# Second attention layer: layer norm moved from VectorE to ScalarE, PSUM banks 5 to 7 reassigned, and the PE and DVE schedules re-staggered over one extra trip

A Trainium2 kernel in raw Bass, reviewed for correctness before it was run.

## The reference

~~~python
import numpy as np
import jax
import jax.numpy as jnp
def _softmax(x, axis=-1):
    return jax.nn.softmax(x, axis=axis)
def _gelu(x):
    return jax.nn.gelu(x, approximate=True)
def _silu(x):
    return jax.nn.silu(x)
def _sigmoid(x):
    return jax.nn.sigmoid(x)
def _layernorm(x, axis=-1, eps=1e-05):
    m = jnp.mean(x, axis=axis, keepdims=True)
    v = jnp.var(x, axis=axis, keepdims=True)
    return (x - m) / jnp.sqrt(v + eps)
def _scatter_add(tgt, idx, src, axis=0):
    return tgt.at[idx].add(src)
def _segment_sum(src, seg, n):
    return jax.ops.segment_sum(src, seg, n)
kernel_name = 'mk_hybrid_d1_jaxref_r8_0af0e0'
def setup_inputs(seed: int=0):
    np.random.seed(seed)
    _w = jnp.asarray
    def _L0_attn_a_setup():
        import jax, jax.numpy as jnp
        import numpy as np
        key = jax.random.key(seed)
        ks = jax.random.split(key, 8)
        B, L, DIM, INNER = (4, 512, 128, 64)
        return {'x': jax.random.normal(ks[0], (B, L, DIM), dtype=jnp.float32), 'w_a': jax.random.normal(ks[1], (2 * INNER, DIM), dtype=jnp.float32) * DIM ** (-0.5), 'w_x': jax.random.normal(ks[2], (2 * INNER, DIM), dtype=jnp.float32) * DIM ** (-0.5), 'w_out': jax.random.normal(ks[3], (DIM, INNER), dtype=jnp.float32) * INNER ** (-0.5), 'mat_v_real': jax.random.normal(ks[4], (INNER, INNER), dtype=jnp.float32), 'mat_v_imag': jax.random.normal(ks[5], (INNER, INNER), dtype=jnp.float32), 'last_hidden_real': jax.random.normal(ks[6], (INNER,), dtype=jnp.float32), 'last_hidden_imag': jax.random.normal(ks[7], (INNER,), dtype=jnp.float32)}
    _L0_attn_a_in = _L0_attn_a_setup()
    def _L0_attn_b_setup():
        import jax, jax.numpy as jnp
        import numpy as np
        B, L, E, H = (2, 512, 128, 16)
        D = E // H
        CHUNK = 32
        def _linear_attention(x, W_qkv, W_out):
            Bz, Lz, Ez = x.shape
            scale = D ** (-0.5)
            qkv = x @ W_qkv.T
            qkv = qkv.reshape(Bz, Lz, 3, H, D).transpose(2, 0, 3, 1, 4)
            q, k, v = (qkv[0], qkv[1], qkv[2])
            q = (jax.nn.elu(q) + 1.0) * scale
            k = jax.nn.elu(k) + 1.0
            nc = Lz // CHUNK
            def to_chunks(t):
                return t.reshape(Bz, H, nc, CHUNK, D).transpose(2, 0, 1, 3, 4)
            qc, kc, vc = (to_chunks(q), to_chunks(k), to_chunks(v))
            causal = jnp.tril(jnp.ones((CHUNK, CHUNK), dtype=x.dtype))
            def step(carry, inp):
                S, Z = carry
                qi, ki, vi = inp
                attn = jnp.einsum('bhld,bhmd->bhlm', qi, ki) * causal
                num = jnp.einsum('bhlm,bhme->bhle', attn, vi) + jnp.einsum('bhld,bhde->bhle', qi, S)
                den = attn.sum(-1) + jnp.einsum('bhld,bhd->bhl', qi, Z)
                S = S + jnp.einsum('bhmd,bhme->bhde', ki, vi)
                Z = Z + ki.sum(axis=2)
                return ((S, Z), (num, den))
            S0 = jnp.zeros((Bz, H, D, D), dtype=x.dtype)
            Z0 = jnp.zeros((Bz, H, D), dtype=x.dtype)
            _, (num, den) = jax.lax.scan(step, (S0, Z0), (qc, kc, vc))
            num = num.transpose(1, 2, 0, 3, 4).reshape(Bz, H, Lz, D)
            den = den.transpose(1, 2, 0, 3).reshape(Bz, H, Lz)
            den = jnp.maximum(den, 1e-06)
            out = num / den[..., None]
            out = out.transpose(0, 2, 1, 3).reshape(Bz, Lz, Ez)
            return out @ W_out.T
        key = jax.random.key(seed)
        k1, k2, k3 = jax.random.split(key, 3)
        x = jax.random.normal(k1, (B, L, E), dtype=jnp.float32)
        W_qkv = jax.random.normal(k2, (3 * E, E), dtype=jnp.float32) * 0.02
        W_out = jax.random.normal(k3, (E, E), dtype=jnp.float32) * 0.02
        return {'x': x, 'W_qkv': W_qkv, 'W_out': W_out}
    _L0_attn_b_in = _L0_attn_b_setup()
    def _L0_ffn_setup():
        import jax, jax.numpy as jnp
        import numpy as np
        import math
        B, L, D = (4, 512, 128)
        F = 512
        E = 16
        CAP_FACTOR = 1.0
        EPS = 1e-05
        key = jax.random.key(seed)
        ks = jax.random.split(key, 8)
        std = 0.02
        return {'x': jax.random.normal(ks[0], (B, L, D), dtype=jnp.float32), 'norm_weight': jnp.ones((D,), dtype=jnp.float32), 'router_weight': jax.random.normal(ks[1], (E, D), dtype=jnp.float32) * std, 'router_bias': jnp.zeros((E,), dtype=jnp.float32), 'fc1_weight': jax.random.normal(ks[2], (E, F, D), dtype=jnp.float32) * std, 'fc1_bias': jnp.zeros((E, F), dtype=jnp.float32), 'fc2_weight': jax.random.normal(ks[3], (E, D, F), dtype=jnp.float32) * std, 'fc2_bias': jnp.zeros((E, D), dtype=jnp.float32)}
    _L0_ffn_in = _L0_ffn_setup()
    _d = {'L0_attn_a_x': _L0_attn_a_in['x'], 'L0_attn_a_w_a': _L0_attn_a_in['w_a'], 'L0_attn_a_w_x': _L0_attn_a_in['w_x'], 'L0_attn_a_w_out': _L0_attn_a_in['w_out'], 'L0_attn_a_mat_v_real': _L0_attn_a_in['mat_v_real'], 'L0_attn_a_mat_v_imag': _L0_attn_a_in['mat_v_imag'], 'L0_attn_a_last_hidden_real': _L0_attn_a_in['last_hidden_real'], 'L0_attn_a_last_hidden_imag': _L0_attn_a_in['last_hidden_imag'], 'L0_attn_b_W_qkv': _L0_attn_b_in['W_qkv'], 'L0_attn_b_W_out': _L0_attn_b_in['W_out'], 'L0_ffn_norm_weight': _L0_ffn_in['norm_weight'], 'L0_ffn_router_weight': _L0_ffn_in['router_weight'], 'L0_ffn_router_bias': _L0_ffn_in['router_bias'], 'L0_ffn_fc1_weight': _L0_ffn_in['fc1_weight'], 'L0_ffn_fc1_bias': _L0_ffn_in['fc1_bias'], 'L0_ffn_fc2_weight': _L0_ffn_in['fc2_weight'], 'L0_ffn_fc2_bias': _L0_ffn_in['fc2_bias']}
    _x0 = _d['L0_attn_a_x']
    _d['L0_attn_a_x'] = jax.random.normal(jax.random.fold_in(jax.random.key(seed), 1), (2, 2048, 128), dtype=_x0.dtype)
    del _x0
    return _d
def reference(L0_attn_a_x, L0_attn_a_w_a, L0_attn_a_w_x, L0_attn_a_w_out, L0_attn_a_mat_v_real, L0_attn_a_mat_v_imag, L0_attn_a_last_hidden_real, L0_attn_a_last_hidden_imag, L0_attn_b_W_qkv, L0_attn_b_W_out, L0_ffn_norm_weight, L0_ffn_router_weight, L0_ffn_router_bias, L0_ffn_fc1_weight, L0_ffn_fc1_bias, L0_ffn_fc2_weight, L0_ffn_fc2_bias):
    def _L0_attn_a_ref(x, w_a, w_x, w_out, mat_v_real, mat_v_imag, last_hidden_real, last_hidden_imag):
        import jax, jax.numpy as jnp
        import numpy as np
        b, l, dim = x.shape
        inner = mat_v_real.shape[0]
        V = jax.lax.complex(mat_v_real, mat_v_imag)
        Vinv = jnp.linalg.inv(V)
        h0 = jax.lax.complex(last_hidden_real, last_hidden_imag)
        xf = x.astype(jnp.float32)
        a2 = (xf @ w_a.T).reshape(b, l, inner, 2)
        a_mag2 = a2[..., 0] ** 2 + a2[..., 1] ** 2
        a = jax.lax.complex(a2[..., 0], a2[..., 1]) * (jax.lax.rsqrt(a_mag2) * jax.nn.sigmoid(jnp.log(a_mag2)))
        x2 = (xf @ w_x.T).reshape(b, l, inner, 2)
        x_mag2 = x2[..., 0] ** 2 + x2[..., 1] ** 2
        xc = jax.lax.complex(x2[..., 0], x2[..., 1]) * (jax.lax.rsqrt(x_mag2) * x_mag2)
        x_roll = jnp.concatenate([jnp.broadcast_to(h0, (b, 1, inner)), xc[:, :-1]], axis=1)
        u = jnp.einsum('mn,bln->blm', Vinv, x_roll)
        def combine(c1, c2):
            a1, b1 = c1
            a2_, b2 = c2
            return (a2_ * a1, a2_ * b1 + b2)
        _, s = jax.lax.associative_scan(combine, (a, a * u), axis=1)
        h = jnp.einsum('mn,bln->blm', V, s) + xc
        return (h.real @ w_out.T).astype(x.dtype)
    def _L0_attn_b_ref(x, W_qkv, W_out):
        import jax, jax.numpy as jnp
        import numpy as np
        B, L, E, H = (2, 512, 128, 16)
        D = E // H
        CHUNK = 32
        def _linear_attention(x, W_qkv, W_out):
            Bz, Lz, Ez = x.shape
            scale = D ** (-0.5)
            qkv = x @ W_qkv.T
            qkv = qkv.reshape(Bz, Lz, 3, H, D).transpose(2, 0, 3, 1, 4)
            q, k, v = (qkv[0], qkv[1], qkv[2])
            q = (jax.nn.elu(q) + 1.0) * scale
            k = jax.nn.elu(k) + 1.0
            nc = Lz // CHUNK
            def to_chunks(t):
                return t.reshape(Bz, H, nc, CHUNK, D).transpose(2, 0, 1, 3, 4)
            qc, kc, vc = (to_chunks(q), to_chunks(k), to_chunks(v))
            causal = jnp.tril(jnp.ones((CHUNK, CHUNK), dtype=x.dtype))
            def step(carry, inp):
                S, Z = carry
                qi, ki, vi = inp
                attn = jnp.einsum('bhld,bhmd->bhlm', qi, ki) * causal
                num = jnp.einsum('bhlm,bhme->bhle', attn, vi) + jnp.einsum('bhld,bhde->bhle', qi, S)
                den = attn.sum(-1) + jnp.einsum('bhld,bhd->bhl', qi, Z)
                S = S + jnp.einsum('bhmd,bhme->bhde', ki, vi)
                Z = Z + ki.sum(axis=2)
                return ((S, Z), (num, den))
            S0 = jnp.zeros((Bz, H, D, D), dtype=x.dtype)
            Z0 = jnp.zeros((Bz, H, D), dtype=x.dtype)
            _, (num, den) = jax.lax.scan(step, (S0, Z0), (qc, kc, vc))
            num = num.transpose(1, 2, 0, 3, 4).reshape(Bz, H, Lz, D)
            den = den.transpose(1, 2, 0, 3).reshape(Bz, H, Lz)
            den = jnp.maximum(den, 1e-06)
            out = num / den[..., None]
            out = out.transpose(0, 2, 1, 3).reshape(Bz, Lz, Ez)
            return out @ W_out.T
        return _linear_attention(x, W_qkv, W_out)
    def _L0_ffn_ref(x, norm_weight, router_weight, router_bias, fc1_weight, fc1_bias, fc2_weight, fc2_bias):
        import jax, jax.numpy as jnp
        import numpy as np
        import math
        B, L, D = (4, 512, 128)
        F = 512
        E = 16
        CAP_FACTOR = 1.0
        EPS = 1e-05
        b, l, d = x.shape
        n_tokens = b * l
        n_experts = router_weight.shape[0]
        capacity = max(1, math.ceil(CAP_FACTOR * n_tokens / n_experts))
        top_k = min(capacity, n_tokens)
        xf = x.reshape(n_tokens, d)
        rms = jnp.sqrt(jnp.mean(xf * xf, axis=-1, keepdims=True) + EPS)
        xn = xf / rms * norm_weight
        logits = xn @ router_weight.T + router_bias
        probs = jax.nn.softmax(logits, axis=-1)
        _, idx = jax.lax.top_k(logits.T, top_k)
        xe = xn[idx]
        h = jnp.einsum('ecd,efd->ecf', xe, fc1_weight) + fc1_bias[:, None, :]
        h = jax.nn.gelu(h, approximate=False)
        y = jnp.einsum('ecf,edf->ecd', h, fc2_weight) + fc2_bias[:, None, :]
        gates = jnp.take_along_axis(probs.T, idx, axis=1)
        flat_idx = idx.reshape(-1)
        contrib = (y * gates[:, :, None]).reshape(-1, d)
        output = jnp.zeros((n_tokens, d), dtype=x.dtype).at[flat_idx].add(contrib)
        gate_sums = jnp.zeros((n_tokens, 1), dtype=x.dtype).at[flat_idx].add(gates.reshape(-1, 1))
        assigned = gate_sums > 0
        output = jnp.where(assigned, output / jnp.where(assigned, gate_sums, 1.0), output)
        return output.reshape(b, l, d)
    x = L0_attn_a_x
    x = x + _L0_attn_a_ref(_layernorm(x, axis=-1), L0_attn_a_w_a, L0_attn_a_w_x, L0_attn_a_w_out, L0_attn_a_mat_v_real, L0_attn_a_mat_v_imag, L0_attn_a_last_hidden_real, L0_attn_a_last_hidden_imag)
    x = x + _L0_ffn_ref(_layernorm(x, axis=-1), L0_ffn_norm_weight, L0_ffn_router_weight, L0_ffn_router_bias, L0_ffn_fc1_weight, L0_ffn_fc1_bias, L0_ffn_fc2_weight, L0_ffn_fc2_bias)
    x = x + _L0_attn_b_ref(_layernorm(x, axis=-1), L0_attn_b_W_qkv, L0_attn_b_W_out)
    x = x + _L0_ffn_ref(_layernorm(x, axis=-1), L0_ffn_norm_weight, L0_ffn_router_weight, L0_ffn_router_bias, L0_ffn_fc1_weight, L0_ffn_fc1_bias, L0_ffn_fc2_weight, L0_ffn_fc2_bias)
    return x
_drawn_inputs = setup_inputs
def setup_inputs(seed=0):
    import zlib
    import numpy as np
    out = dict(_drawn_inputs(seed))
    spreads = {'L0_ffn_norm_weight': (1.0, 0.6),
     'L0_ffn_router_bias': (0.0, 0.8),
     'L0_ffn_fc1_bias': (0.0, 0.8),
     'L0_ffn_fc2_bias': (0.0, 0.8)}
    factors = {'L0_attn_a_last_hidden_real': 8.0,
     'L0_attn_a_last_hidden_imag': 8.0,
     'L0_attn_b_W_qkv': 8.0,
     'L0_attn_b_W_out': 8.0,
     'L0_ffn_router_weight': 5.319,
     'L0_ffn_fc1_weight': 8.0,
     'L0_ffn_fc2_weight': 8.0}
    for name, (base, spread) in spreads.items():
        noise = np.random.default_rng([zlib.crc32(name.encode()), seed]).standard_normal(out[name].shape)
        drawn = base * np.exp(spread * noise) if base else spread * noise
        out[name] = jnp.asarray(drawn.astype(out[name].dtype))
    for name, factor in factors.items():
        out[name] = (out[name] * factor).astype(out[name].dtype)
    return out
~~~

## The kernel before

This version passed the check below.

Parts that the change does not touch are left out, as marked.

~~~python
from contextlib import ExitStack
import concourse.bass as bass
from concourse import mybir
F32 = mybir.dt.float32
BF16 = mybir.dt.bfloat16
F16 = mybir.dt.float16
I32 = mybir.dt.int32
U32 = mybir.dt.uint32
ALU = mybir.AluOpType
ACT = mybir.ActivationFunctionType
AX = mybir.AxisListType
P = 128
EPS = 1e-5
class Count:
    def __init__(self, engine, sem):
        self.engine, self.sem, self.n = engine, sem, 0
    def did(self, instruction):
        instruction.then_inc(self.sem, 1)
        self.n += 1
    def settle(self):
        self.engine.wait_ge(self.sem, self.n)
    def step(self, instruction):
        self.did(instruction)
        self.settle()
def build(nc, x, wa, wx, wo, vr, vi, vrT, viT, h0r, h0i, wqkvT, woutT, nw, rwT, rb, f1T, f1b, f2T, f2b, out):
    NB, LT, D = x.shape
    INNER = vr.shape[0]
    NTOK = NB * LT
    NT = NTOK // P
    TPG = 4
    NG = NT // TPG
    GW = TPG * P
    NK = LT // GW
    LEVELS = LT.bit_length() - 1
    NE = rwT.shape[1]
    NF = f1T.shape[2]
    FT = NF // P
    CAP = NTOK // NE
    TW = D + NE
    AW = D + 1
    NCH = P // NE
    tab = [nc.dram_tensor(f"tab{f}", [NTOK, TW], F32).ap() for f in range(2)]
    acc = [[nc.dram_tensor(f"acc{f}{i}", [NTOK, AW], F32).ap() for i in range(2)] for f in range(2)]
    cntd = [nc.dram_tensor(f"cntd{f}", [P, GW], F32).ap() for f in range(2)]
    with ExitStack() as ctx:
        def sb(name, shape, dt=F32):
            return ctx.enter_context(nc.sbuf_tensor(name, shape, dt))
        def sem(name):
            return ctx.enter_context(nc.semaphore(name))
        ps = ctx.enter_context(nc.psum_tensor("ps", [P, 8, GW], F32))
# ... lines 51 to 61 left out
        VV = sb("VV", [INNER, 4, INNER])
        RT = sb("RT", [P, P])
        Rm = sb("Rm", [P, P])
        XX = sb("XX", [P, 2, P])
        Zm = sb("Zm", [P, P])
        aI = sb("aI", [P, 2, P])
        BD = sb("BD", [P, 3, P])
# ... lines 69 to 76 left out
        SS = carve(2 * LT).rearrange("p (c t) -> p c t", c=2)
        XC = carve(2 * (LT + 1)).rearrange("p (c t) -> p c t", c=2)
# ... lines 79 to 83 left out
        MB = tbf[:, 3600:3600 + 3 * 2 * D].rearrange("p (i b d) -> p i b d", i=3, b=NB)
# ... lines 85 to 107 left out
        L = carve(GW)
# ... lines 109 to 118 left out
        RX = 4
        XE = carve(RX * 2 * TW).rearrange("p (r h w) -> p r h w", r=RX, h=2)
# ... lines 121 to 125 left out
        HD = 8
        NH = D // HD
        wqkv = sb("wqkv", [P, 3, P])
        wou = sb("wou", [P, D])
        sel = sb("sel", [P, 2, 32])
        off[0] = 0
        qn, kn, Zs, Zc, On = (carve(2 * GW).rearrange("p (r t) -> p r t", r=2) for _ in range(5))
        KV = carve(3 * GW).rearrange("p (r t) -> p r t", r=3)
        ST = carve(2 * HD * GW).rearrange("p (r i t) -> p r i t", r=2, i=HD)
        exq, exk = carve(GW), carve(GW)
        rden = carve(TPG * NH)
        rd = carve(2 * GW).rearrange("p (r t e h) -> p r t e h", r=2, t=TPG, h=NH)
        WV = carve(HD * P).rearrange("p (i h a) -> p i h a", i=HD, h=NH)
        assert off[0] <= 18440
        RS = tbf[:, HD * GW:(HD + 1) * GW]
        QS = tbf[:, 0:HD * GW].rearrange("p (i t) -> p i t", i=HD)
        wb_in = sem("wb_in")
        q_prod, q_neg, q_exp, q_ready = (sem(n) for n in ("q_prod", "q_neg", "q_exp", "q_ready"))
        k_prod, k_neg, k_exp, k_ready = (sem(n) for n in ("k_prod", "k_neg", "k_exp", "k_ready"))
        v_prod, v_used, state_ready, z_ready = (sem(n) for n in ("v_prod", "v_used", "state_ready", "z_ready"))
        qz_ready, qs_ready, den_prod, rden_ready = (sem(n) for n in ("qz_ready", "qs_ready", "den_prod", "rden_ready"))
        wv_ready, rd_ready, rs_ready, rep_prod, num_prod, on_ready = (sem(n) for n in ("wv_ready", "rd_ready", "rs_ready", "rep_prod", "num_prod", "on_ready"))
        fin_prod, x3_ready = sem("fin_prod"), sem("x3_ready")
        wf_in = [sem(f"wf_in{q}") for q in range(4)]
        router_in, b2_in, fb_in = sem("router_in"), sem("b2_in"), sem("fb_in")
        zeroed, tab_stored, cnt_stored, seg_in = sem("zeroed"), sem("tab_stored"), sem("cnt_stored"), sem("seg_in")
        xe_in = [sem(f"xe_in{r}") for r in range(RX)]
        scattered = [sem(f"scattered{i}") for i in range(2)]
        acc_in = [sem(f"acc_in{g}") for g in range(NG)]
        logit_prod, logit_T, logit_ready, exp_in, exped, tab_ready = (sem(n) for n in ("logit_prod", "logit_T", "logit_ready", "exp_in", "exped", "tab_ready"))
        counted, totalled = sem("counted"), sem("totalled")
        cand_ready, cnt_ready, seg16, seg_diff, onehot, slots_ready, idx_ready = (
            sem(n) for n in ("cand_ready", "cnt_ready", "seg16", "seg_diff", "onehot", "slots_ready", "idx_ready"))
        xe_T, xeT_ready, h_prod, h_ready, y_prod, y_ready, x_ready = (
            sem(n) for n in ("xe_T", "xeT_ready", "h_prod", "h_ready", "y_prod", "y_ready", "x_ready"))
        NR = 32
        BITS = 10
        NCOUNT = NR + 2
# ... lines 164 to 169 left out
        vp_ready, root_ready = sem("vp_ready"), sem("root_ready")
        normed, transposed, xT_ready = sem("normed"), sem("transposed"), sem("xT_ready")
        nw_sq, nw_norm, nw_Y, nw_Z, nw_X, nw_new = (sem(s) for s in ("nw_sq", "nw_norm", "nw_Y", "nw_Z", "nw_X", "nw_new"))
        bd_ready, mt_prod, mt_ready = sem("bd_ready"), sem("mt_prod"), sem("mt_ready")
# ... lines 174 to 177 left out
        N_WIDE, N_LAST = 18, 6
        HALVES = 2 * (N_WIDE + N_LAST)
        AT_NORM, AT_STEP, AT_COEF = 12, 6, 18
        WA, WB = 3.5, 3.5 * 3.5 / 4
        block = ctx.enter_context(nc.Block())
        @block.sync
        def _(sp):
# ... lines 185 to 187 left out
            for g in [b * NK + k for k in range(NK) for b in range(NB)]:
                b, k = divmod(g, NK)
                sp.dma_start(xs[:, g * TPG:(g + 1) * TPG, :],
                             x[b, k * GW:(k + 1) * GW, :].rearrange("(t p) d -> p t d", p=P)).then_inc(x_in[g], 16)
            sp.dma_start(waT[:, 0:2, :], wa).then_inc(wab_in, 16)
# ... lines 193 to 205 left out
            sp.dma_start(wqkv[:, :, :], wqkvT.rearrange("d (i n) -> d i n", i=3)).then_inc(wb_in, 16)
            sp.dma_start(wou[:, :], woutT).then_inc(wb_in, 16)
            sp.wait_ge(consts, 2)
            for i in range(2):
# ... lines 210 to 219 left out
            def feed(f):
                sp.wait_ge(x1_ready if f == 0 else x3_ready, NG)
                sp.dma_start(b2[:, :, :], f2b.partition_broadcast(P)).then_inc(b2_in, 16)
                sp.wait_ge(tab_ready, f + 1)
# ... lines 224 to 241 left out
            for g in range(NG):
                b, k = divmod(g, NK)
                sp.wait_ge(x_ready, NG + g + 1)
                sp.dma_start(out[b, k * GW:(k + 1) * GW, :].rearrange("(t p) d -> p t d", p=P),
                             xs[:, g * TPG:(g + 1) * TPG, :]).then_inc(stored, 16)
            sp.wait_ge(stored, 16 * NG)
        @block.gpsimd
        def _(pool):
            G = Count(pool, gstep)
# ... lines 251 to 287 left out
            A = av
            for lv in range(1, LEVELS):
                n = LT >> lv
                B = lev[:, :, lo:lo + n]
# ... lines 292 to 300 left out
                A = B
# ... lines 302 to 328 left out
            for n in range(NG):
                r = n % 2
                pool.wait_ge(z_ready, n + 1)
                if n >= 2:
                    pool.wait_ge(den_prod, n - 1)
                pool.tensor_tensor(Zc[:, r, :], Zs[:, r, :], qn[:, r, :], ALU.mult).then_inc(qz_ready, 1)
                for i in range(HD):
                    u = n * HD + i
                    pool.wait_ge(state_ready, u + 1)
                    if n >= 1:
# ... lines 339 to 342 left out
        def _(act):
            act.wait_ge(inv_in, 16 * 8)
            nc.scalar.activation(Zm[:, :], Rm[:, :], ACT.Square, accum_out=nrm[:, 0:1]).then_inc(nw_sq, 1)
            def root(run):
                act.wait_ge(vp_ready, run + 1)
                nc.scalar.activation(s_rt, s_vp, ACT.Sqrt).then_inc(root_ready, 1)
            def keep_xT(run, n, g):
                act.wait_ge(transposed, run * NG + n + 1)
                nc.scalar.activation(xT[:, g * GW:(g + 1) * GW], ps[:, 6 + n % 2, :], ACT.Copy).then_inc(xT_ready, 1)
            root(0)
            def squares(k):
                act.wait_ge(projected, k + 1)
                if k >= 1:
                    act.wait_ge(mag_ready, k)
                for q in range(4):
                    last = nc.scalar.activation(sq[:, q, :], ps[:, q, :], ACT.Square)
                last.then_inc(squared, 1)
                nc.scalar.activation(av[:, :, k * GW:(k + 1) * GW], ps[:, 0:2, :], ACT.Copy)
                nc.scalar.activation(XC[:, :, 1 + k * GW:1 + (k + 1) * GW], ps[:, 2:4, :], ACT.Copy).then_inc(raw_ready, 1)
                act.wait_ge(mag_ready, k + 1)
                if k >= 1:
                    act.wait_ge(proj_used, k)
                nc.scalar.activation(rt2, mag, ACT.Sqrt).then_inc(rooted, 1)
            for k in range(NK):
# ... lines 367 to 371 left out
            def feed(f):
                run = 1 + 2 * f
                root(run)
                act.wait_ge(fb_in, 16 * (2 + NCH))
                for n in range(NG):
                    act.wait_ge(transposed, run * NG + n + 1)
                    nc.scalar.activation(xT[:, n * GW:(n + 1) * GW], ps[:, 6 + n % 2, :], ACT.Copy, scale=nwc[:, 0:1]
                                         ).then_inc(xT_ready, 1)
                act.wait_ge(exp_in, f + 1)
                nc.scalar.activation(exs, exs, ACT.Exp).then_inc(exped, 1)
                for e in range(NE):
                    n = f * NE + e
                    act.wait_ge(h_prod, n + 1)
                    if n >= 2:
                        act.wait_ge(y_prod, n - 1)
                    for t in range(FT):
                        last = nc.scalar.activation(hT[:, e % 2, t, :],
                                                    ps[:, 2 * (e % 2) + t // 2, (t % 2) * CAP:(t % 2 + 1) * CAP],
                                                    ACT.Gelu, bias=b1[:, e, t:t + 1])
                    last.then_inc(h_ready, 1)
            feed(0)
            root(2)
            act.wait_ge(x_ready, NG)
            act.wait_ge(wb_in, 32)
            for i in range(2):
                w = wqkv[:, 2, i::2].rearrange("p (h j) -> p j h", h=NH)
                for j in range(HD // 2):
                    last = nc.scalar.activation(WV[:, 4 * i + j, :, :], w[:, j, :].rearrange("p (h a) -> p h a", a=1
                                                                                            ).to_broadcast([P, NH, HD]), ACT.Copy)
            last.then_inc(wv_ready, 1)
            def exp_min(prod, bank, ex, ready, neg, exped, n):
                act.wait_ge(prod, n + 1)
                if n >= 1:
                    act.wait_ge(ready, n)
                nc.scalar.activation(ex, ps[:, bank, :], ACT.Relu, scale=-1.0).then_inc(neg, 1)
                act.wait_ge(neg, n + 1)
                nc.scalar.activation(ex, ex, ACT.Exp, scale=-1.0).then_inc(exped, 1)
            def spread(n):
                act.wait_ge(rden_ready, n + 1)
                if n >= 2:
                    act.wait_ge(rep_prod, n - 1)
                nc.scalar.activation(rd[:, n % 2, :, :, :],
                                     rden.rearrange("p (t a h) -> p t a h", t=TPG, a=1).to_broadcast([P, TPG, HD, NH]), ACT.Copy
                                     ).then_inc(rd_ready, 1)
            def keep_spread(n):
                act.wait_ge(rep_prod, n + 1)
                if n >= 1:
                    act.wait_ge(on_ready, n)
                nc.scalar.activation(RS, ps[:, 7, :], ACT.Copy).then_inc(rs_ready, 1)
            for n in range(NG):
                act.wait_ge(transposed, 2 * NG + n + 1)
                nc.scalar.activation(xT[:, n * GW:(n + 1) * GW], ps[:, 5, :], ACT.Copy).then_inc(xT_ready, 1)
                exp_min(q_prod, 6, exq, q_ready, q_neg, q_exp, n)
                exp_min(k_prod, 5, exk, k_ready, k_neg, k_exp, n)
                if n >= 2:
                    keep_spread(n - 2)
                if n >= 1:
                    spread(n - 1)
            keep_spread(NG - 2)
            spread(NG - 1)
            keep_spread(NG - 1)
            feed(1)
        @block.tensor
        def _(pe):
            pe.wait_ge(consts, 1)
            def transposes(run, n, tiles):
                pe.wait_ge(normed, run * NG + n + 1)
                if run * NG + n >= 2:
                    pe.wait_ge(xT_ready, run * NG + n - 1)
# ... lines 441 to 457 left out
            for k in range(NK):
                for b in range(NB):
                    inverse(AT_NORM + 2 + AT_STEP * k + b)
                    if k == 0 and b == 0:
                        pe.wait_ge(wab_in, 32)
                    transposes(0, 2 * k + b, lambda t: stage[:, b * TPG + t, :])
                for b in range(NB):
                    pe.wait_ge(xT_ready, 2 * k + b + 1)
# ... lines 466 to 569 left out
                            pe.wait_ge(y_ready, n - 2)
                        for h in range(2):
                            for t in range(FT):
                                last = nc.tensor.matmul(ps[:, 6 + m % 2, h * P:(h + 1) * P], hT[:, m % 2, t, h * P:(h + 1) * P],
                                                        f2w[:, m, t, :], start=(t == 0), stop=(t == FT - 1))
                        last.then_inc(y_prod, 1)
            feed(0)
            def to_xT(m):
                pe.wait_ge(normed, 2 * NG + m + 1)
                pe.wait_ge(x_ready, NG)
                if m >= 1:
                    pe.wait_ge(k_ready, m)
                if m >= 2:
                    pe.wait_ge(rden_ready, m - 1)
                for t in range(TPG):
                    last = nc.tensor.transpose(ps[:, 5, t * P:(t + 1) * P], stage[:, (m % 2) * TPG + t, :], ident[:, :])
                last.then_inc(transposed, 1)
            def project_q(m):
                pe.wait_ge(xT_ready, 2 * NG + m + 1)
                if m >= 1:
                    pe.wait_ge(q_ready, m)
                if m >= 3:
                    pe.wait_ge(x3_ready, m - 2)
                nc.tensor.matmul(ps[:, 6, :], wqkv[:, 0, :], xT[:, m * GW:(m + 1) * GW], start=True, stop=True).then_inc(q_prod, 1)
            def project_k(m):
                nc.tensor.matmul(ps[:, 5, :], wqkv[:, 1, :], xT[:, m * GW:(m + 1) * GW], start=True, stop=True).then_inc(k_prod, 1)
            def spread_v(n, i):
                u = n * HD + i
                if u >= 4:
                    pe.wait_ge(v_used, u - 3)
                pe.wait_ge(xT_ready, 2 * NG + n + 1)
                if u == 0:
                    pe.wait_ge(wv_ready, 1)
                nc.tensor.matmul(ps[:, u % 4, :], WV[:, i, :, :].rearrange("p h a -> p (h a)"), xT[:, n * GW:(n + 1) * GW], start=True, stop=True).then_inc(v_prod, 1)
            def numerator(n, i):
                pe.wait_ge(qs_ready, n * HD + 4 * i + 4)
                if i == 0 and n >= 1:
                    pe.wait_ge(on_ready, n)
                for j in range(4):
                    last = nc.tensor.matmul(ps[32 * j:32 * j + 32, 4, :], sel[:, i, :], QS[:, 4 * i + j, :],
                                            start=(i == 0), stop=(i == 1), skip_group_check=True)
                last.then_inc(num_prod, 1)
            def denominator(n):
                pe.wait_ge(qz_ready, n + 1)
                if n + 1 < NG:
                    pe.wait_ge(k_ready, n + 2)
                for t in range(TPG):
                    last = nc.tensor.matmul(ps[:, 5, t * NH:(t + 1) * NH], Zc[:, n % 2, t * P:(t + 1) * P], sel[:, 0, 0:NH],
                                            start=True, stop=True)
                last.then_inc(den_prod, 1)
            def spread_reciprocals(n):
                pe.wait_ge(rd_ready, n + 1)
                if n >= 1:
                    pe.wait_ge(rs_ready, n)
                for t in range(TPG):
                    last = nc.tensor.matmul(ps[:, 7, t * P:(t + 1) * P], rd[:, n % 2, t, :, :].rearrange("p e h -> p (e h)"), ident[:, :], start=True, stop=True)
                last.then_inc(rep_prod, 1)
            def project_out(n):
                pe.wait_ge(on_ready, n + 1)
                if n + 2 < NG:
                    pe.wait_ge(q_ready, n + 3)
                for t in range(TPG):
                    last = nc.tensor.matmul(ps[:, 6, t * P:(t + 1) * P], On[:, n % 2, t * P:(t + 1) * P], wou[:, :],
                                            start=True, stop=True)
                last.then_inc(fin_prod, 1)
            pe.wait_ge(consts, 4)
            pe.wait_ge(wb_in, 32)
            to_xT(0)
            project_q(0)
            project_k(0)
            for n in range(NG + 1):
                for i in range(HD):
                    if n < NG:
                        spread_v(n, i)
                    if n + 1 < NG and i in (1, 2, 3):
                        (to_xT, project_q, project_k)[i - 1](n + 1)
                    if n >= 1 and i == 3:
                        numerator(n - 1, 1)
                    if n >= 1 and i == 4:
                        spread_reciprocals(n - 1)
                    if n < NG and i == 5:
                        denominator(n)
                    if n >= 1 and i == 6:
                        project_out(n - 1)
                    if n < NG and i == 7:
                        numerator(n, 0)
            feed(1)
        @block.vector
        def _(dve):
            V = Count(dve, dstep)
            def tt(o, a, b, op):
                return nc.vector.tensor_tensor(o, a, b, op)
            def ts(o, a, s1, s2, op0, op1=None, **kw):
                if op1 is None:
                    return nc.vector.tensor_scalar(o, a, s1, s2, op0, **kw)
                return nc.vector.tensor_scalar(o, a, s1, s2, op0, op1, **kw)
            def stt(o, a, s, b, op0, op1, **kw):
                return nc.vector.scalar_tensor_tensor(o, a, s, b, op0, op1, **kw)
            def stats(g):
                for t in range(TPG):
                    V.did(nc.vector.bn_stats(bst[:, g * TPG + t, :], xs[:, g * TPG + t, :]))
            def scales(run, mul, eps, between=lambda: None):
                V.settle()
                V.did(tt(s_d, bst[:, :, 1], bst[:, :, 4], ALU.subtract))
                V.did(tt(s_w, bst[:, :, 2], bst[:, :, 5], ALU.add))
                V.step(tt(s_mean, bst[:, :, 1], bst[:, :, 4], ALU.add))
                V.did(nc.vector.tensor_scalar(s_mean, s_mean, 0.5, None, ALU.mult))
                V.step(tt(s_d, s_d, s_d, ALU.mult))
                V.step(nc.vector.scalar_tensor_tensor(s_w, s_d, P / 4.0, s_w, ALU.mult, ALU.add))
                nc.vector.tensor_scalar(s_vp, s_w, mul / P, eps, ALU.mult, ALU.add).then_inc(vp_ready, 1)
                between()
                dve.wait_ge(root_ready, run + 1)
                V.step(nc.vector.reciprocal(s_r, s_rt))
                V.step(tt(s_q, s_r, s_r, ALU.mult))
                V.step(tt(s_q, s_q, s_vp, ALU.mult))
                V.step(nc.vector.tensor_scalar(s_q, s_q, -0.5, 1.5, ALU.mult, ALU.add))
                V.step(tt(s_r, s_r, s_q, ALU.mult))
            def normalise(run, n, g, dst):
                for t in range(TPG):
                    j = g * TPG + t
                    last = nc.vector.tensor_scalar(dst(t), xs[:, j, :], s_mean[:, j:j + 1], s_r[:, j:j + 1],
                                                   ALU.subtract, ALU.mult)
                last.then_inc(normed, 1)
            dve.wait_ge(inv_in, 16 * 8)
            dve.wait_ge(nw_sq, 1)
# ... lines 695 to 706 left out
            def inverse(n=1):
                for _ in range(n):
# ... lines 709 to 711 left out
                    if half == 0:
                        dve.wait_ge(nw_Y, i + 1)
                        stt(Zm[:, :], ps[:, 5, 0:P], -1.0, aI[:, 0 if i < N_WIDE else 1, :], ALU.mult, ALU.add).then_inc(nw_Z, 1)
                    else:
                        dve.wait_ge(nw_X, i + 1)
                        ts(XX[:, :, :].rearrange("p a b -> p (a b)"), ps[:, 4, 0:2 * P], WB if i < N_WIDE else 1.0, None, ALU.mult
                           ).then_inc(nw_new, 1)
                    done[0] += 1
            order = [b * NK + k for k in range(NK) for b in range(NB)]
            for g in order:
                dve.wait_ge(x_in[g], 16)
                stats(g)
                inverse()
            scales(0, 1.0, EPS, lambda: inverse())
            inverse(AT_NORM - done[0])
            assert done[0] == AT_NORM
# ... lines 728 to 734 left out
            def coefficients(k):
# ... lines 736 to 747 left out
                X = XC[:, :, 1 + k * GW:1 + (k + 1) * GW]
# ... lines 749 to 751 left out
                A = av[:, :, k * GW:(k + 1) * GW]
# ... lines 753 to 786 left out
            for k in range(NK):
                H = GW // 2
# ... lines 789 to 791 left out
                U = ps[:, 4 + 2 * (k % 2):6 + 2 * (k % 2), :]
# ... lines 793 to 800 left out
            for lv in range(1, LEVELS):
                s, n = 1 << lv, LT >> (lv + 1)
                dve.wait_ge(lev_ready, 2 * lv)
                A = lev[:, :, lv_at[lv]:lv_at[lv] + 2 * n]
# ... lines 805 to 809 left out
            for lv in range(LEVELS - 2, -1, -1):
                s, n = 1 << lv, (LT >> (lv + 1)) - 1
                A = lev[:, :, lv_at[lv]:lv_at[lv] + 2 * (n + 1)] if lv else av
# ... lines 813 to 819 left out
            for n in range(2 * NK):
                dve.wait_ge(ao_ready, n + 1)
                row = xs[:, :, :].rearrange("p (b j) d -> p b j d", b=NB)[:, :, 2 * n:2 * n + 2, :]
                tt(row, row, ps[:, n % 4, :].rearrange("p (t b d) -> p b t d", t=2, b=NB), ALU.add).then_inc(x1_ready, 1)
                dve.wait_ge(x1_ready, n + 1)
                for j in (2 * n, 2 * n + 1, NT // 2 + 2 * n, NT // 2 + 2 * n + 1):
                    V.did(nc.vector.bn_stats(bst[:, j, :], xs[:, j, :]))
            def feed(f):
# ... lines 828 to 832 left out
                dve.wait_ge(logit_prod, f + 1)
                ts(L, ps[:, 0, :], rbc[:, 0:1], None, ALU.add).then_inc(logit_ready, 1)
                dve.wait_ge(logit_T, f + 1)
                lt = ps[:, 1, :].rearrange("p (t e) -> p t e", e=NE)
# ... lines 837 to 846 left out
                if f == 0:
                    V.step(tt(bits[:, 0:32], ione[:, :], ish[:, :], ALU.logical_shift_left))
                ts(junk, L, 0.0, None, ALU.is_ge, ALU.add, accum_out=cn[:, 0:1]).then_inc(counted, 1)
                dve.wait_ge(exped, f + 1)
                V.step(nc.vector.tensor_reduce(smx, ex, AX.X, ALU.add))
# ... lines 852 to 860 left out
                def bit(r, at):
                    ts(junk, L, cand.bitcast(F32), None, ALU.is_ge, ALU.add, accum_out=cn[:, 0:1]).then_inc(counted, 1)
                    tt(basis, M, nb[:, bass.ds(r, 1)], ALU.bitwise_or).then_inc(cand_ready, 1)
                    dve.wait_ge(totalled, at + (base + 2))
                    stt(flip, ps[:, 2, 0:1], CAP - 0.5, bits[:, bass.ds(r, 1)], ALU.is_ge, ALU.mult).then_inc(cand_ready, 1)
                    dve.wait_ge(cand_ready, at * 4 + (f * 4 * (NR - 1) + 2))
                    stt(cand, basis, flip, bits[:, bass.ds(r + 1, 1)], ALU.bitwise_xor, ALU.bitwise_or).then_inc(cand_ready, 1)
                    tt(M, basis, flip, ALU.bitwise_xor).then_inc(cand_ready, 1)
                    dve.wait_ge(cand_ready, at * 4 + (f * 4 * (NR - 1) + 4))
# ... lines 870 to 877 left out
                V.step(tt(hi, hi, cand, ALU.add))
                V.did(ts(lo, lo, 0xFFFF, None, ALU.bitwise_and))
                V.step(ts(hi, hi, 16, None, ALU.logical_shift_left))
                V.step(tt(thr, hi, lo, ALU.bitwise_or))
                T = thr.bitcast(F32)
                V.did(ts(gt, L, T, None, ALU.is_gt, ALU.add, accum_out=cn[:, 1:2]))
                ts(eq, L, T, None, ALU.is_equal, ALU.add, accum_out=cn[:, 2:3]).then_inc(counted, 1)
                dve.wait_ge(counted, base + NR + 1)
                V.did(nc.vector.tensor_tensor_scan(cnt, eq, eq, 0.0, ALU.add, ALU.max))
                dve.wait_ge(totalled, base + NR + 1)
                need = tk[:, 8:9]
                V.step(ts(need, ps[:, 2, 1:2], -1.0, float(CAP), ALU.mult, ALU.add))
                V.step(tt(need, need, ps[:, 2, 2:3], ALU.subtract))
                V.step(stt(eq, cnt, need, eq, ALU.is_le, ALU.mult))
                stt(gt, eq, 0.0, gt, ALU.add, ALU.add, accum_out=cn[:, 3:4]).then_inc(counted, 1)
                dve.wait_ge(counted, base + NR + 2)
                dve.wait_ge(totalled, base + NR + 2)
                V.step(nc.vector.tensor_copy(tk[:, 9:10], ps[:, 2, 3:4]))
                nc.vector.tensor_tensor_scan(cnt, gt, gt, tk[:, 9:10], ALU.add, ALU.max).then_inc(cnt_ready, 1)
                dve.wait_ge(seg_in, 16 * NCH * (f + 1))
                nc.vector.tensor_copy(cs16, csg).then_inc(seg16, 1)
# ... lines 899 to 905 left out
                for h in range(2):
                    V.did(ts(lev3[:, h * NE:(h + 1) * NE, :], ps[:, 4 + h, :].rearrange("p (e t) -> p e t", e=NE)[:, :, 0:31],
                             scol[:, h:h + 1], None, ALU.is_le))
                V.settle()
                V.step(nc.vector.tensor_reduce(lesum, lev3, AX.X, ALU.add))
                col = ps[:, 4:6, :].rearrange("p h (e t) -> p (h e) t", e=NE)[:, :, 31:32]
                V.step(stt(lesum, col.rearrange("p a t -> p (a t)"), -32.0, lesum, ALU.mult, ALU.add))
                ts(idx[:, :], lesum, 32.0 * P, None, ALU.add).then_inc(idx_ready, 1)
                dve.wait_ge(b2_in, 16 * (f + 1))
                def keep_xe(e):
                    n = f * NE + e
                    dve.wait_ge(xe_T, n + 1)
                    if n >= 2:
                        dve.wait_ge(h_prod, n - 1)
                    ts(xeT[:, e % 2, :], ps[:, 4 + e % 2, 0:CAP], nwc[:, 0:1], None, ALU.mult
                       ).then_inc(xeT_ready, 1)
                keep_xe(0)
                for e in range(NE):
# ... lines 924 to 932 left out
                    for h in range(2):
                        V.did(ts(y[:, h, 0:D], y[:, h, 0:D], XE[:, e % RX, h, D + e:D + e + 1], None, ALU.mult))
                    nc.vector.tensor_copy(y[:, :, D:AW], XE[:, e % RX, :, D + e:D + e + 1]).then_inc(y_ready, 1)
                for g in range(NG):
                    t = slice(g * TPG, (g + 1) * TPG)
                    dve.wait_ge(acc_in[g], 32 * (f + 1))
                    V.step(tt(tb[:, t, 0:AW], tb[:, t, 0:AW], acc1[:, t, :], ALU.add))
                    gs = tb[:, t, D:AW].rearrange("p t a -> p (t a)")
                    V.step(stt(rinv[:, t], gs, 0.0, gs, ALU.is_equal, ALU.add))
                    V.step(nc.vector.reciprocal(rinv[:, t], rinv[:, t]))
                    for j in range(g * TPG, (g + 1) * TPG):
                        last = stt(xs[:, j, :], tb[:, j, 0:D], rinv[:, j:j + 1], xs[:, j, :], ALU.mult, ALU.add)
                    last.then_inc(x_ready, 1)
                    if f == 0:
                        dve.wait_ge(x_ready, g + 1)
                        stats(g)
            feed(0)
            scales(2, 1.0, EPS)
            def norm_b(n):
                if n >= 2:
                    dve.wait_ge(transposed, 2 * NG + n - 1)
                normalise(2, n, n, lambda t: stage[:, (n % 2) * TPG + t, :])
            def take_q(n):
                dve.wait_ge(q_exp, n + 1)
                if n >= 2:
                    dve.wait_ge(qs_ready, HD * (n - 1))
                stt(qn[:, n % 2, :], ps[:, 6, :], 0.0, exq, ALU.max, ALU.add).then_inc(q_ready, 1)
            def take_k(n):
                r = n % 2
                dve.wait_ge(k_exp, n + 1)
                stt(kn[:, r, :], ps[:, 5, :], 0.0, exk, ALU.max, ALU.add).then_inc(k_ready, 1)
                dve.wait_ge(k_ready, n + 1)
                if n % NK:
                    dve.wait_ge(z_ready, n)
                nc.vector.tensor_tensor_scan(Zs[:, r, :], kn[:, r, :], kn[:, r, :], Zs[:, 1 - r, GW - 1:GW] if n % NK else 0.0,
                                             ALU.add, ALU.max).then_inc(z_ready, 1)
            def times_k(u):
                dve.wait_ge(v_prod, u + 1)
                if u >= 3:
                    dve.wait_ge(state_ready, u - 2)
                tt(KV[:, u % 3, :], ps[:, u % 4, :], kn[:, u // HD % 2, :], ALU.mult).then_inc(v_used, 1)
            def running_sum(u):
                n, i = divmod(u, HD)
                r = n % 2
                dve.wait_ge(v_used, u + 1)
                if n >= 2:
                    dve.wait_ge(qs_ready, u - 2 * HD + 1)
                if n % NK:
                    dve.wait_ge(state_ready, u - HD + 1)
                nc.vector.tensor_tensor_scan(ST[:, r, i, :], ones[:, 0:1].to_broadcast([P, GW]), KV[:, u % 3, :], ST[:, 1 - r, i, GW - 1:GW] if n % NK else 0.0,
                                             ALU.mult, ALU.add).then_inc(state_ready, 1)
            def take_den(n):
                dve.wait_ge(den_prod, n + 1)
                if n >= 1:
                    dve.wait_ge(rd_ready, n)
                V.step(ts(rden, ps[:, 5, 0:TPG * NH], 1e-6 * HD ** 0.5, None, ALU.max))
                nc.vector.reciprocal(rden, rden).then_inc(rden_ready, 1)
            def divide(n):
                dve.wait_ge(num_prod, 2 * (n + 1))
                dve.wait_ge(rs_ready, n + 1)
                if n >= 2:
                    dve.wait_ge(fin_prod, n - 1)
                tt(On[:, n % 2, :], ps[:, 4, :], RS, ALU.mult).then_inc(on_ready, 1)
            def add_out(n):
                dve.wait_ge(fin_prod, n + 1)
                row = xs[:, n * TPG:(n + 1) * TPG, :].rearrange("p t d -> p (t d)")
                tt(row, row, ps[:, 6, :], ALU.add).then_inc(x3_ready, 1)
                dve.wait_ge(x3_ready, n + 1)
                stats(n)
            norm_b(0)
            norm_b(1)
            take_q(0)
            take_k(0)
            times_k(0)
            for n in range(NG + 1):
                for i in range(HD):
                    u = n * HD + i
                    if i == HD - 1 and n + 1 < NG:
                        dve.wait_ge(k_ready, n + 2)
                    if u + 1 < NG * HD:
                        times_k(u + 1)
                    if n < NG:
                        running_sum(u)
                    if i == 0 and n + 2 < NG:
                        norm_b(n + 2)
                    if i == 3 and n + 1 < NG:
                        take_q(n + 1)
                    if i == 4 and n + 1 < NG:
                        take_k(n + 1)
                    if i == 5 and n >= 1:
                        divide(n - 1)
                    if i == 6 and n < NG:
                        take_den(n)
                    if i == 7 and n >= 1:
                        add_out(n - 1)
            feed(1)
def kernel(**inputs):
    import numpy as np
    import concourse.bacc as bacc
    from concourse.bass_utils import run_bass_kernel_spmd as run
    i = {k[3:]: np.asarray(v) for k, v in inputs.items()}
    inner, dim = i["attn_a_w_out"].shape[1], i["attn_a_w_out"].shape[0]
    E, F, _ = i["ffn_fc1_weight"].shape
    p = 128
    arrays = {
        "x": i["attn_a_x"],
        "wa": i["attn_a_w_a"].reshape(inner, 2, dim).transpose(2, 1, 0),
# ... lines 1040 to 1054 left out
    args = {k: nc.dram_tensor(f"in_{k}", v.shape, mybir.dt.from_np(v.dtype), kind="ExternalInput").ap() for k, v in arrays.items()}
    args["out"] = nc.dram_tensor("out_0", arrays["x"].shape, F32, kind="ExternalOutput").ap()
# ... lines 1057 to 1060 left out
~~~

## The change

The change takes the layer norm of the linear-attention layer off VectorE. It precomputes a per-token shift `-mean * r` in `s_d` and lets ScalarE apply `scale * x + bias` with `ACT.Identity`. The denominator moves from bank 5 to bank 6 and the output projection from bank 6 to bank 7, so the next group's transpose no longer waits for the denominator. Numerator, output projection and residual add run later, in a loop of `NG + 2` trips, so that PE and DVE stall less on each other.

~~~diff
--- before.py
+++ after.py
@@ -144,9 +144,9 @@
         k_prod, k_neg, k_exp, k_ready = (sem(n) for n in ("k_prod", "k_neg", "k_exp", "k_ready"))
         v_prod, v_used, state_ready, z_ready = (sem(n) for n in ("v_prod", "v_used", "state_ready", "z_ready"))
         qz_ready, qs_ready, den_prod, rden_ready = (sem(n) for n in ("qz_ready", "qs_ready", "den_prod", "rden_ready"))
         wv_ready, rd_ready, rs_ready, rep_prod, num_prod, on_ready = (sem(n) for n in ("wv_ready", "rd_ready", "rs_ready", "rep_prod", "num_prod", "on_ready"))
-        fin_prod, x3_ready = sem("fin_prod"), sem("x3_ready")
+        fin_prod, x3_ready, shift_ready = sem("fin_prod"), sem("x3_ready"), sem("shift_ready")
         wf_in = [sem(f"wf_in{q}") for q in range(4)]
         router_in, b2_in, fb_in = sem("router_in"), sem("b2_in"), sem("fb_in")
         zeroed, tab_stored, cnt_stored, seg_in = sem("zeroed"), sem("tab_stored"), sem("cnt_stored"), sem("seg_in")
         xe_in = [sem(f"xe_in{r}") for r in range(RX)]
@@ -390,8 +390,19 @@
                                                     ACT.Gelu, bias=b1[:, e, t:t + 1])
                     last.then_inc(h_ready, 1)
             feed(0)
             root(2)
+            def norm(n):
+                if n >= 2:
+                    act.wait_ge(transposed, 2 * NG + n - 1)
+                for t in range(TPG):
+                    j = n * TPG + t
+                    last = nc.scalar.activation(stage[:, (n % 2) * TPG + t, :], xs[:, j, :], ACT.Identity,
+                                                scale=s_r[:, j:j + 1], bias=s_d[:, j:j + 1])
+                last.then_inc(normed, 1)
+            act.wait_ge(shift_ready, 1)
+            norm(0)
+            norm(1)
             act.wait_ge(x_ready, NG)
             act.wait_ge(wb_in, 32)
             for i in range(2):
                 w = wqkv[:, 2, i::2].rearrange("p (h j) -> p j h", h=NH)
@@ -422,8 +433,10 @@
                 act.wait_ge(transposed, 2 * NG + n + 1)
                 nc.scalar.activation(xT[:, n * GW:(n + 1) * GW], ps[:, 5, :], ACT.Copy).then_inc(xT_ready, 1)
                 exp_min(q_prod, 6, exq, q_ready, q_neg, q_exp, n)
                 exp_min(k_prod, 5, exk, k_ready, k_neg, k_exp, n)
+                if n + 2 < NG:
+                    norm(n + 2)
                 if n >= 2:
                     keep_spread(n - 2)
                 if n >= 1:
                     spread(n - 1)
@@ -578,19 +591,17 @@
                 pe.wait_ge(normed, 2 * NG + m + 1)
                 pe.wait_ge(x_ready, NG)
                 if m >= 1:
                     pe.wait_ge(k_ready, m)
-                if m >= 2:
-                    pe.wait_ge(rden_ready, m - 1)
                 for t in range(TPG):
                     last = nc.tensor.transpose(ps[:, 5, t * P:(t + 1) * P], stage[:, (m % 2) * TPG + t, :], ident[:, :])
                 last.then_inc(transposed, 1)
             def project_q(m):
                 pe.wait_ge(xT_ready, 2 * NG + m + 1)
                 if m >= 1:
                     pe.wait_ge(q_ready, m)
-                if m >= 3:
-                    pe.wait_ge(x3_ready, m - 2)
+                if m >= 2:
+                    pe.wait_ge(rden_ready, m - 1)
                 nc.tensor.matmul(ps[:, 6, :], wqkv[:, 0, :], xT[:, m * GW:(m + 1) * GW], start=True, stop=True).then_inc(q_prod, 1)
             def project_k(m):
                 nc.tensor.matmul(ps[:, 5, :], wqkv[:, 1, :], xT[:, m * GW:(m + 1) * GW], start=True, stop=True).then_inc(k_prod, 1)
             def spread_v(n, i):
@@ -611,49 +622,47 @@
                 last.then_inc(num_prod, 1)
             def denominator(n):
                 pe.wait_ge(qz_ready, n + 1)
                 if n + 1 < NG:
-                    pe.wait_ge(k_ready, n + 2)
+                    pe.wait_ge(q_ready, n + 2)
                 for t in range(TPG):
-                    last = nc.tensor.matmul(ps[:, 5, t * NH:(t + 1) * NH], Zc[:, n % 2, t * P:(t + 1) * P], sel[:, 0, 0:NH],
+                    last = nc.tensor.matmul(ps[:, 6, t * NH:(t + 1) * NH], Zc[:, n % 2, t * P:(t + 1) * P], sel[:, 0, 0:NH],
                                             start=True, stop=True)
                 last.then_inc(den_prod, 1)
             def spread_reciprocals(n):
                 pe.wait_ge(rd_ready, n + 1)
                 if n >= 1:
-                    pe.wait_ge(rs_ready, n)
+                    pe.wait_ge(x3_ready, n)
                 for t in range(TPG):
                     last = nc.tensor.matmul(ps[:, 7, t * P:(t + 1) * P], rd[:, n % 2, t, :, :].rearrange("p e h -> p (e h)"), ident[:, :], start=True, stop=True)
                 last.then_inc(rep_prod, 1)
             def project_out(n):
                 pe.wait_ge(on_ready, n + 1)
-                if n + 2 < NG:
-                    pe.wait_ge(q_ready, n + 3)
                 for t in range(TPG):
-                    last = nc.tensor.matmul(ps[:, 6, t * P:(t + 1) * P], On[:, n % 2, t * P:(t + 1) * P], wou[:, :],
+                    last = nc.tensor.matmul(ps[:, 7, t * P:(t + 1) * P], On[:, n % 2, t * P:(t + 1) * P], wou[:, :],
                                             start=True, stop=True)
                 last.then_inc(fin_prod, 1)
             pe.wait_ge(consts, 4)
             pe.wait_ge(wb_in, 32)
             to_xT(0)
             project_q(0)
             project_k(0)
-            for n in range(NG + 1):
+            for n in range(NG + 2):
                 for i in range(HD):
                     if n < NG:
                         spread_v(n, i)
+                    if i == 0 and 1 <= n <= NG:
+                        numerator(n - 1, 0)
+                    if i == 0 and n >= 2:
+                        project_out(n - 2)
                     if n + 1 < NG and i in (1, 2, 3):
                         (to_xT, project_q, project_k)[i - 1](n + 1)
-                    if n >= 1 and i == 3:
+                    if i == 3 and 1 <= n <= NG:
                         numerator(n - 1, 1)
-                    if n >= 1 and i == 4:
+                    if i == 4 and 1 <= n <= NG:
                         spread_reciprocals(n - 1)
-                    if n < NG and i == 5:
+                    if i == 6 and n < NG:
                         denominator(n)
-                    if n >= 1 and i == 6:
-                        project_out(n - 1)
-                    if n < NG and i == 7:
-                        numerator(n, 0)
             feed(1)
         @block.vector
         def _(dve):
             V = Count(dve, dstep)
@@ -947,12 +956,11 @@
                         dve.wait_ge(x_ready, g + 1)
                         stats(g)
             feed(0)
             scales(2, 1.0, EPS)
-            def norm_b(n):
-                if n >= 2:
-                    dve.wait_ge(transposed, 2 * NG + n - 1)
-                normalise(2, n, n, lambda t: stage[:, (n % 2) * TPG + t, :])
+            V.settle()
+            V.step(stt(s_q, s_mean, -1.0, s_r, ALU.mult, ALU.mult))
+            nc.vector.tensor_copy(s_d, s_q).then_inc(shift_ready, 1)
             def take_q(n):
                 dve.wait_ge(q_exp, n + 1)
                 if n >= 2:
                     dve.wait_ge(qs_ready, HD * (n - 1))
@@ -984,9 +992,9 @@
             def take_den(n):
                 dve.wait_ge(den_prod, n + 1)
                 if n >= 1:
                     dve.wait_ge(rd_ready, n)
-                V.step(ts(rden, ps[:, 5, 0:TPG * NH], 1e-6 * HD ** 0.5, None, ALU.max))
+                V.step(ts(rden, ps[:, 6, 0:TPG * NH], 1e-6 * HD ** 0.5, None, ALU.max))
                 nc.vector.reciprocal(rden, rden).then_inc(rden_ready, 1)
             def divide(n):
                 dve.wait_ge(num_prod, 2 * (n + 1))
                 dve.wait_ge(rs_ready, n + 1)
@@ -995,37 +1003,33 @@
                 tt(On[:, n % 2, :], ps[:, 4, :], RS, ALU.mult).then_inc(on_ready, 1)
             def add_out(n):
                 dve.wait_ge(fin_prod, n + 1)
                 row = xs[:, n * TPG:(n + 1) * TPG, :].rearrange("p t d -> p (t d)")
-                tt(row, row, ps[:, 6, :], ALU.add).then_inc(x3_ready, 1)
+                tt(row, row, ps[:, 7, :], ALU.add).then_inc(x3_ready, 1)
                 dve.wait_ge(x3_ready, n + 1)
                 stats(n)
-            norm_b(0)
-            norm_b(1)
             take_q(0)
             take_k(0)
             times_k(0)
-            for n in range(NG + 1):
+            for n in range(NG + 2):
                 for i in range(HD):
                     u = n * HD + i
                     if i == HD - 1 and n + 1 < NG:
                         dve.wait_ge(k_ready, n + 2)
                     if u + 1 < NG * HD:
                         times_k(u + 1)
                     if n < NG:
                         running_sum(u)
-                    if i == 0 and n + 2 < NG:
-                        norm_b(n + 2)
+                    if i == 1 and n >= 2:
+                        add_out(n - 2)
                     if i == 3 and n + 1 < NG:
                         take_q(n + 1)
                     if i == 4 and n + 1 < NG:
                         take_k(n + 1)
-                    if i == 5 and n >= 1:
+                    if i == 5 and 1 <= n <= NG:
                         divide(n - 1)
-                    if i == 6 and n < NG:
+                    if i == 7 and n < NG:
                         take_den(n)
-                    if i == 7 and n >= 1:
-                        add_out(n - 1)
             feed(1)
 def kernel(**inputs):
     import numpy as np
     import concourse.bacc as bacc
~~~

## The check

The check is the build for the chip, then a run in the instruction-level simulator with its race detector on. The run must end, and the outputs must be finite and agree with the reference within bounds. The ways it can end:

A. it passes
B. a data race: two accesses to the same memory (SBUF, PSUM or DRAM) that nothing orders, a PSUM bank conflict among them
C. a semaphore race: a wait that different increments can meet, or an increment or clear that is not ordered with a wait and can change what the wait sees
D. deadlock or hang: instructions wait on each other for ever, whether the build finds the cycle, the simulator stops, or the run times out
E. NaN or inf turns up in an output or on the way
F. wrong values: finite, but they differ from the reference by more than the check allows
G. a read of memory that was never written or still holds another tile's data, or an access out of bounds
H. the build refuses the kernel: no space, an operand or instruction that the hardware rules do not allow, or a check of the builder such as low-precision accumulation
I. the chip stops the program with an error

## The review, before the run

Sizes: NG = 8, NK = 4, TPG = 4, HD = 8, GW = 512. PE events are written (trip, i).

**Bank 6 (Q, denominator).**
- Q(n+1) is issued at PE (n,2) and Den(n) at (n,6). Den(n) waits `q_ready, n + 2`, so `take_q(n+1)` has finished. The ACT Relu read precedes that through `q_neg` and `q_exp`.
- Q(m) waits `rden_ready, m - 1`, which covers Den(m-2), the last denominator in the bank.
- The least trusted place is Den(7). There is no Q(8), so its own guards do not name `take_den(6)`. PE has already passed SR(6) at (7,4), which waits `rd_ready, 7`. That comes from `spread(6)`, which waits `rden_ready, 7`. The read is therefore ordered before Den(7).

**Bank 7 (reciprocal spread, output projection).**
- The order is SR(n) at (n+1,4), `keep_spread(n)`, `divide(n)`, Out(n) at (n+2,0), `add_out(n)`, SR(n+1).
- Out(n) waits `on_ready, n + 1`, and `divide(n)` waits `rs_ready, n + 1`, so the ACT read is over.
- SR(n) waits `x3_ready, n`, so `add_out(n-1)` is over. Dropping the old `rs_ready` wait is safe.

**Bank 5 (T, K).**
- K(m) follows Q(m), which waits `xT_ready`. T(m+1) waits `k_ready`. The denominator has left this bank, so T needs no `rden_ready`.

**Bank 4.**
- Num0(n) waits `on_ready, n`. Num1 follows on PE, with only other banks written between. The order of `num_prod` counts is unchanged, so existing waits keep their meaning.

**`stage`, `xs`, `s_r`, `s_d`.**
- `shift_ready` follows `scales(2)` and a settled `s_q`. DVE had already waited on every `x_ready` before `stats(g)`. ACT's `norm(0)` is safe although it stands before `act.wait_ge(x_ready, NG)`.
- `norm(n)` waits `transposed, 2 * NG + n - 1`, exactly T(n-2), the last reader of that half of `stage`.
- `add_out(n)` writes the `xs` rows that `norm(n)` read, but only after T(n) and Out(n).
- The next `scales` rewrites `s_d` after `add_out(7)`, which is after `norm(7)`.
- The tile definitions of `s_*` are not shown. `s_d`, `s_mean` and `s_w` are live together in `scales`. An alias of `s_d` with `s_r` would break this; nothing suggests one.

**`normed` has two incrementing engines.**
- DVE's run-1 increments precede `shift_ready`, and PE has consumed them. DVE's run-3 increments follow `fin_prod, 8`, hence all eight ACT increments. No wait can be met by the wrong set.

**Other ring buffers.**
- `Zs` reuse: Q(n) and K(n) on PE follow Den(n-2), which waited `qz_ready`; `qn` waits `qs_ready`.
- `Zc` waits `den_prod`, `rd` waits `rep_prod`, `On` waits `fin_prod`, and `RS` waits `on_ready`.

**Deadlock.** Trip n was traced:
- ACT trip n does xT(n), exp q, exp k, `norm(n+2)`, `keep_spread(n-2)`, `spread(n-1)`.
- `keep_spread(n-2)` needs SR(n-2) at PE (n-1,4), which needs `add_out(n-3)` at DVE (n-1,1) and Out(n-3) at PE (n-1,0).
- `spread(n-1)` needs `take_den(n-1)` at DVE (n-1,7). That needs Den(n-1) at PE (n-1,6) and V(n,0), and V(n,0) needs xT(n), the first step of ACT trip n.
- `divide(n-1)` at DVE (n,5) needs `keep_spread(n-1)` in ACT trip n+1, which needs SR(n-1) at PE (n,4). No cycle appears.
- V looks ahead four slots, and `times_k` needs at most one slot ahead.

**Tail.** Num covers groups 0 to 7 in trips 1 to 8, Out and `add_out` cover 0 to 7 in trips 2 to 9, and `divide` covers trips 1 to 8. The ACT tail runs `keep_spread(6)`, `spread(7)`, `keep_spread(7)`. `fin_prod`, `x3_ready`, `on_ready` and `rs_ready` close at 8, and `num_prod` at 16.

**Instruction rules and numerics.**
- ScalarE computes func(scale·in + bias) with per-partition pointers, as the Trainium skill's "ScalarE: Activation LUTs" page states; identity is a cheap function in every table set.
- `x*r - mean*r` in fp32 differs only by rounding, though the second router's top-k could in principle flip a close tie.
- Den writes all 64 columns that are read, and Out writes all 512.

Chances: A 90%, B 3%, C 1%, D 2%, E 0.5%, F 2%, G 0.5%, H 0.8%, I 0.2%.

Forecast: A

## The result

The version passed the check.

## Which parts matter

Each of these was run through the same check:

- the change without its part at lines 615 to 632 (from `pe.wait_ge(k_ready, n + 2)`) of the kernel before: failed with a data race ("PsumBankConflict: PSUM bank conflict (core 0): DVE READ(ps) and the earlier PE WRITE(ps) both use PSUM bank 6, partitions 0-31, and nothing orders them: the earlier instruction is PE instruction #602 and engine DVE is only synchronized with PE instructions through #594. Two engines may not access one 2048-byte PSUM bank within the same 32-partition quadrant at the same time, reads included and whether or not their bytes overlap (here partitions 0-127 on PE and 0-127 on DVE): the bank is one single-ported RAM per partition and the hardware does not arbitr")
- the change without its part at lines 951 to 1003 (from `def norm_b(n):`) of the kernel before: deadlocked ("DeadlockException: Deadlock detected! / simulate(): machine quiescent with 39 timeline(s) still parked — deadlock: /   core 0 I-1247: parked on SemWait { wait: SyncWait { sync_type: semaphore, id: 125, ant_name: Some("shift_ready"), wait_mode: sem_ge_imm, wait_value: Some(1), wait_reg: None }, receive_overhead_ns: 8 }")

## Why

Bank 6 now holds the query projection and the denominator. `project_q(m)` waits `pe.wait_ge(rden_ready, m - 1)`, so `take_den(m-2)` has read the bank. That cover is double: `project_q(m)` also waits for `xT(m)`, and ACT issues `xT(m)` after `spread(m-2)`, which waits for the same `rden_ready` count. `denominator(n)` waits `pe.wait_ge(q_ready, n + 2)`, so `take_q(n+1)` is over. The last group has no such wait. There PE has already passed `spread_reciprocals(6)`, whose `rd_ready` rests on `spread(6)` and so on `take_den(6)`.

The run without lines 615 to 632 tests this move. In it `denominator` stays in bank 5 and `project_out` in bank 6, while `take_den` already reads bank 6. The detector reports a DVE read and a PE write in bank 6.

The message names neither call, but code order leaves one kind of pair, first met as:
- `project_out(0)` is issued at PE trip 2, i = 0, and waits for `divide(0)`, which DVE issues at trip 1, i = 5.
- `take_den(1)` comes later on DVE, at trip 1, i = 7, so that wait does not cover it.
- The old `q_ready` wait in `project_out(0)` asks for `take_q(2)`, at DVE trip 1, i = 3, which is also too early.

In that variant `take_den` would also have read something other than the denominators. The race is what the run reported.

Bank 7 alternates between the reciprocal spread and the output projection.
- `project_out(n)` waits `on_ready, n + 1`. `divide(n)` precedes that increment and waits `rs_ready, n + 1`, so ACT has copied the bank out.
- The way back depends on `pe.wait_ge(x3_ready, n)` in `spread_reciprocals(n)`. Its other wait, `rd_ready, n + 1`, reaches only `take_den(n)` at DVE trip n, i = 7. The reader `add_out(n-1)` stands at DVE trip n+1, i = 1.
- By the code, keeping the old `rs_ready, n` wait there while moving `project_out` to bank 7 would have left that read unordered. That slip alone was not run.

Bank 5 is left to the transpose and the key projection, so the `rden_ready` wait in `to_xT` has nothing left to protect. `k_ready` still does.

The layer norm now crosses from DVE to ACT through one count. ACT runs `root(2)` and then `act.wait_ge(shift_ready, 1)`, before `norm(0)`. The only increment is DVE's `nc.vector.tensor_copy(s_d, s_q).then_inc(shift_ready, 1)`, placed after `scales(2, 1.0, EPS)`. The run without lines 951 to 1003 has no such increment, and the simulator stops with a timeline parked on `shift_ready` for value 1. That is a wait with no producer, not a cycle.

`stage` is protected on reuse by `transposed, 2 * NG + n - 1`. `add_out(n)` overwrites the `xs` rows that `norm(n)` read only after `transposed` and the products that follow from it.

The longer loops match. Numerator groups 0 to 7 run in trips 1 to 8, and `project_out` and `add_out` in trips 2 to 9.

`ACT.Identity` with `s_r` as scale and `s_d` as bias computes `x*r - mean*r`, the old expression up to rounding. The full run agreed within bounds. How close any router tie came is not shown.

Not run: the ACT edits, the `project_q` edit and the loop edits, each left out alone. Each failing variant keeps several edits out together, so neither isolates one line.

## On a chip

The simulator's bank check rests on semaphore order, which also holds on a chip, but the rounding of the new ScalarE layer norm there, and so any close router choice after it, was not run. The Trainium skill's "ScalarE: Activation LUTs" page reports scale and bias as one fused multiply-add with a single rounding, measured on trn2. Whether the new schedule is faster is shown by nothing above.

## The review in hindsight

The forecast was right. What decided it was following each PSUM bank through its alternating users. The step on bank 7, "SR(n) waits `x3_ready, n`, so `add_out(n-1)` is over", names the edge that the new bank sharing needs. The step on the last group, "PE has already passed SR(6) at (7,4), which waits `rd_ready, 7`", closes the one group where the conditional wait of `denominator` falls away.

The check of `normed` was also sound: two engines now increment it, and the review showed that each set of increments is finished before the other begins.

The runs with parts left out support the emphasis on bank assignment and on `shift_ready`. The first failed on bank 6, and the second parked on the handoff the review placed after `scales(2)`.

One point could have been sharper. The review cited `rden_ready, m - 1` as Q(m)'s cover without noting that `xT_ready` already implies it through ACT's order, while `x3_ready` in `spread_reciprocals` has no such second cover.

## What to carry to other kernels

When a product moves to another PSUM bank, list all users of that bank in issue order and find for each next writer the waits that cover the earlier readers on every engine; move the writer, the readers and the waits together. The run with the PE edits at lines 615 to 632 held back while DVE's readers moved ended in a bank conflict. When work moves to another engine, check that its new semaphore has an increment reachable before the wait: without it, the run parked on `shift_ready`. Where a wait is conditional at the loop's end, look for the edge that covers the last trips.
